# A change to a kernel

A Trainium2 kernel in raw Bass. Each change is traced through the code before it is run; then its result is given, and at the end why.

## The inputs

The reference program's inputs, by name, type and shape:

~~~text
x: float32 [3125, 256]
src: int32 [50000]
dst: int32 [50000]
edge_weight1: float32 [50000, 1]
L0_gnn_mW1: float32 [513, 256]
L0_gnn_mb1: float32 [256]
L0_gnn_ln_g: float32 [256]
L0_gnn_ln_b: float32 [256]
L0_gnn_mW2: float32 [256, 256]
L0_gnn_mb2: float32 [256]
L0_gnn_uW1: float32 [512, 256]
L0_gnn_ub1: float32 [256]
L0_gnn_uW2: float32 [256, 256]
L0_gnn_ub2: float32 [256]
L0_mix_Wqkv: float32 [1536, 256]
L0_mix_Wout: float32 [256, 512]
L0_mix_bout: float32 [256]
L0_ffn_gamma: float32 [256]
L0_ffn_beta: float32 [256]
L0_ffn_Wr: float32 [256, 8]
L0_ffn_br: float32 [8]
L0_ffn_W1: float32 [8, 256, 512]
L0_ffn_b1: float32 [8, 512]
L0_ffn_W2: float32 [8, 512, 256]
L0_ffn_b2: float32 [8, 256]
~~~

## The kernel

This version passes the check below. Parts that the changes do not touch are left out, as marked.

~~~python
import concourse.bass as bass
from concourse import mybir
from contextlib import ExitStack
F32 = mybir.dt.float32
F32R = mybir.dt.float32r
F16 = mybir.dt.float16
I32 = mybir.dt.int32
U32 = mybir.dt.uint32
U16 = mybir.dt.uint16
ALU = mybir.AluOpType
ACT = mybir.ActivationFunctionType
AX = mybir.AxisListType
EPS = 1e-5
ROUND = 12582912.0
RSQRT_MAGIC = 1597463007
class Steps:
    def __init__(self, engine, semaphore):
        self.engine, self.semaphore, self.count, self.turns = engine, semaphore, 0, None
    def did(self, instruction):
        instruction.then_inc(self.semaphore, 1)
        self.count += 1
    def join(self):
        self.engine.wait_ge(self.semaphore, self.count if self.turns is None else self.turns + self.count)
# ... lines 24 to 28 left out
def gps_layer(nc, x, src, dst, edge_weight1, mW1, mb1, ln_g, ln_b, mW2, mb2, uW1, ub1, uW2, ub2,
# ... lines 30 to 32 left out
    NP = 125
    NB = N // NP
    EC = E // NP
    KD = D // 128
    G = 2
# ... lines 38 to 46 left out
    UNITS = ((E + NB * GROUPS * (CHUNK - 1)) // CHUNK + NB * (UNIT_CHUNKS - 1)) // UNIT_CHUNKS
# ... lines 48 to 55 left out
    NE, _, HID = W1.shape
    HC = HID // 128
    TOPK = 2
    SLOT_TILES = (TOPK * N + NE * 127) // 128
    KT = TOPK * NB
# ... lines 61 to 68 left out
    with ctx:
        def sem(name):
            return ctx.enter_context(nc.semaphore(name))
# ... lines 72 to 76 left out
        def at(name, shape, dt, owner, byte=0):
            return nc.alloc_sbuf_tensor_at(name, shape, dt, offset=place[owner] + byte)
# ... lines 79 to 83 left out
        def inside(name, shape, dt, owner):
            t = at(name, shape, dt, owner, filled[owner])
            filled[owner] += nbytes(shape, dt)
            assert filled[owner] <= size_of[owner], (owner, name, filled[owner])
            return t
        NODE = NB * D * 4
# ... lines 90 to 100 left out
        res = at("res_t", [128, NB, D], F32, "res")
# ... lines 102 to 139 left out
        assert 2 * NODE >= 2 * GC * 4 * (128 + 4 * PLACES) + GC * 4 * PLACES
# ... lines 141 to 143 left out
        lane_e, place_e, dst_e, row_e = (at(n, [128, EC], F32, "work", 1600 * i)
                                         for i, n in enumerate(("lane_e_t", "place_e_t", "dst_e_t", "row_e_t")))
        w_hi_e, w_lo_e = (at(n, [128, EC], F32R, "work", 1600 * (4 + i)) for i, n in enumerate(("w_hi_e_t", "w_lo_e_t")))
        sort_sb = at("sort_sb_t", [128, GROUPS, RUNS, CHUNK, 4], F32, "edges")
        table_in = at("table_in_t", [128, LOADS, 512], F32, "work", 20480)
        bias_bc = at("bias_bc_t", [128, D], F32, "work", 32768)
        bout_bc = at("bout_bc_t", [128, D], F32, "work", 33792)
        wkv_nat = at("wkv_nat_t", [128, 2 * QC, D], F32, "work", 20480)
        wout_nat = at("wout_nat_t", [128, KD, NQ], F32, "work", 28672)
        dst_stage = [at(f"dst_stage{i}", [128, D], F32, "work", 1024 * i) for i in range(2)]
        kv_sq = at("kv_sq_t", [128, 2 * NQ], F32, "work", 2048)
        k_n = [at(f"k_n{i}", [128, NQ], F32, "work", 6144 + 2048 * i) for i in range(2)]
        v_n = [at(f"v_n{i}", [128, NQ], F32, "work", 10240 + 2048 * i) for i in range(2)]
        msg1 = at("msg1_t", [128, TURN, G, D], F32, "work")
        hotT = at("hotT_t", [128, 2, UE], F32R, "work", 20480)
        msg1n = at("msg1n_t", [128, 2, G, D], F32, "work", 22528)
        SPLIT = (KD * G - 1) * 128
        msg1T_hi = at("msg1T_hi_t", [128, 2, SPLIT], F32R, "work", 26624)
# ... lines 162 to 172 stand in the diff
        w2_rest = at("w2_rest_t", [128, NE, HC, D], F32R, "blocks")
        w2_lead = at("w2_lead_t", [128, NE, HC, D], F32R, "weights")
        b2_bc = at("b2_bc_t", [128, NE, D], F32, "blocks", 32768)
        slot_x = [at(f"slot_x{i}", [128, D], F32, "work", 1024 * i) for i in range(4)]
        slot_xT = [at(f"slot_xT{i}", [128, KD, 128], F32, "work", 4096 + 1024 * i) for i in range(2)]
        slot_h = [at(f"slot_h{i}", [128, HID], F32, "work", 6144 + 2048 * i) for i in range(2)]
        slot_hT = [at(f"slot_hT{i}", [128, HC, 128], F32R, "work", 10240 + 2048 * i) for i in range(2)]
        slot_hR = [at(f"slot_hR{i}", [128, HC, 128], F32R, "work", 24576 + 2048 * i) for i in range(2)]
        slot_y = [at(f"slot_y{i}", [128, D], F32, "work", 14336 + 1024 * i) for i in range(2)]
        slot_z = [at(f"slot_z{i}", [128, D], F32, "work", 16384 + 1024 * i) for i in range(2)]
        sum_a = at("sum_a_t", [128, N * D // 128], F32, "res")
        sum_b = at("sum_b_t", [128, N * D // 128], F32, "work")
        BATCH = 5
        tile_hot = at("tile_hot", [128, 2, BATCH, SLOT_TILES], F32, "work", NODE + 4480)
        tile_val = at("tile_val", [128, 2, BATCH, 2, SLOT_TILES], F32, "work", NODE)
        w = lambda n, s, t=F32: inside(n, s, t, "weights")
# ... lines 189 to 191 left out
        hot = at("hot_t", [128, TURN, G, 128], F32R, "weights", filled["weights"])
        wkvT = w("wkvT", [128, KD, 2 * NQ])
        wq_nat = w("wq_nat", [128, QC, D])
        ident_r = at("ident_r", [128, 128], F32R, "weights", filled["weights"] - 2048)
        w2_hi = at("w2_hi_t", [128, KD, D], F32R, "weights", filled["weights"])
# ... lines 197 to 207 left out
        earlier = s("earlier", [128, 128])
        ones = s("ones", [128, 128])
# ... lines 210 to 219 left out
        logit0 = s("logit0", [128, NE])
        eps2_col = s("eps2_col", [128, 1])
# ... lines 222 to 224 left out
        meanvar = s("meanvar", [128, NB, 2])
        rstd = s("rstd", [128, NB])
# ... lines 227 to 230 left out
        wmean = at("wmean", [128, KD * 2 * HEADS], F32, "work", 15360)
        lb_bc = at("lb_bc_t", [128, KD, 128], F32, "work", 17408)
        shift = at("shift_t", [128, D], F32, "work", 18432)
        beta_bc = at("beta_bc_t", [128, KD, 128], F32, "work", 14336)
# ... lines 235 to 240 left out
        nw_t = s("nw_t", [128, 2, G])
        place["w2c_raw"], size_of["w2c_raw"], filled["w2c_raw"] = place["weights"] + 4096, 2048, 0
        e = lambda n, sh, t=F32: inside(n, sh, t, "w2c_raw")
        est = e("est", [128, TURN, G, 6])
        emv = e("emv", [128, TURN, G, 2])
        nw_y = e("nw_y", [128, TURN, G])
        nw_b = e("nw_b", [128, TURN, G])
        nw_v = e("nw_v", [128, 2, G])
        nw_s = e("nw_s", [128, 2, G])
# ... lines 250 to 257 stand in the diff
        top_e = at("top_e", [128, NB, 8], U32, "edges", 6400)
        top_f = inside("top_f", [128, TOPK, NB], F32, "late")
        slot_i = inside("slot_i", [128, TOPK, NB], I32, "late")
# ... lines 261 to 267 stand in the diff
        e_til = inside("e_til", [128, NE], F32, "late")
        e_end = inside("e_end", [128, NE], F32, "late")
        e_le = at("e_le", [1, SLOT_TILES, NE], F32, "edges", 0)
        tile_f = inside("tile_f", [1, SLOT_TILES], F32, "late")
        tile_e = inside("tile_e", [1, SLOT_TILES], I32, "late")
        lane_hot = inside("lane_hot", [128, 2, BATCH, 128], F32, "late")
        slot_q = inside("slot_q", [128, 2, KT], I32, "late")
        lane_f = inside("lane_f", [128, KT], F32, "late")
        slot_t = inside("slot_t", [128, KT], F32, "late")
        from_row = inside("from_row", [128, SLOT_TILES], I32, "late")
        to_row = inside("to_row", [128, SLOT_TILES], I32, "late")
        no_token = inside("no_token", [128, SLOT_TILES], F32, "late")
        gate = inside("gate", [128, SLOT_TILES + 2], F32, "late")
        gate_now = inside("gate_now", [128, 4], F32, "late")
        ps = ctx.enter_context(nc.psum_tensor("ps", [128, 8, 512], F32))
        def bank(b, n=512, rows=128, first=0):
            return ps[0:rows, b, first:first + n]
        edges_in, x_in, mw1_in, bw_in = sem("edges_in"), sem("x_in"), sem("mw1_in"), sem("bw_in")
        wmix_in, small_in, upd_w_in, uw1_in = sem("wmix_in"), sem("small_in"), sem("upd_w_in"), sem("uw1_in")
        zeros_out, recs_in = sem("zeros_out"), sem("recs_in")
        consts, fills, sort_consts = sem("consts"), sem("fills"), sem("sort_consts")
        dve_step, act_step, pool_step = sem("dve_step"), sem("act_step"), sem("pool_step")
        wT_ps, wT_sb = sem("wT_ps"), sem("wT_sb")
        src_in, onehot_ok, place_ps, placed, prep_ps, prep_ok = (sem(n) for n in (
# ... lines 292 to 294 left out
        reached_ok, sort_in, sort_ps, sort_ok, chunk_ps, chunk_ok = (sem(n) for n in (
            "reached_ok", "sort_in", "sort_ps", "sort_ok", "chunk_ps", "chunk_ok"))
        scattered, table_ps = sem("scattered"), sem("table_ps")
        table_sb = sem("table_sb")
        var_ok, sd_ok, xn_ok, xnT_ps, xnT_sb = sem("var_ok"), sem("sd_ok"), sem("xn_ok"), sem("xnT_ps"), sem("xnT_sb")
        pads_ok, tab_ps, tab_sb, dst_sb = sem("pads_ok"), sem("tab_ps"), sem("tab_sb"), sem("dst_sb")
        dst_out = [sem(f"dst_out{i}") for i in range(2)]
        kv_ps, sq_sb, v_sb, ss_ok, kvsd_ok, kn_ok, dots_ps = (sem(n) for n in (
            "kv_ps", "sq_sb", "v_sb", "ss_ok", "kvsd_ok", "kn_ok", "dots_ps"))
        wrg_ok, router_ps, logit0_ok, hpre_ps, mixed_ps, mixed_ok, hpre_sb = (sem(n) for n in (
            "wrg_ok", "router_ps", "logit0_ok", "hpre_ps", "mixed_ps", "mixed_ok", "hpre_sb"))
        wkv_centered, diag_ok, mixP_ps, mixP_sb, mixG_ps, mixG_sb = (sem(n) for n in (
            "wkv_centered", "diag_ok", "mixP_ps", "mixP_sb", "mixG_ps", "mixG_sb"))
        row_in = [sem(f"row_in{k}") for k in range(TURN)]
        hot_ready, hotT_ps, hotT_sb, pre_ps, pre_sb, msg1_sb, msg1n_sb = (sem(n) for n in (
            "hot_ready", "hotT_ps", "hotT_sb", "pre_ps", "pre_sb", "msg1_sb", "msg1n_sb"))
        hot_weight, rstd_ok, newton_step = sem("hot_weight"), sem("rstd_ok"), sem("newton_step")
        msg1T_ps, msg1T_sb, msg1T_lo_sb, w2_split, msg2_ps, msg2_sb, sum_ps, sum_sb = (sem(n) for n in (
            "msg1T_ps", "msg1T_sb", "msg1T_lo_sb", "w2_split", "msg2_ps", "msg2_sb", "sum_ps", "sum_sb"))
        aggT_ps, aggT_sb, hid_ps, hid_pre, hid_sb, upd_ps, x2_ok = (sem(n) for n in (
            "aggT_ps", "aggT_sb", "hid_ps", "hid_pre", "hid_sb", "upd_ps", "x2_ok"))
        var2_ok, sd2_ok, rstd2_ok, xm_ok, x2T_ps, x2T_sb, logit_ps = (sem(n) for n in (
# ... lines 317 to 322 stand in the diff
        slot_in = [sem(f"slot_in{k}") for k in range(4)]
        added = [sem(f"added{i}") for i in range(2)]
        total_zero, gate_ok, sz_sb = sem("total_zero"), sem("gate_ok"), sem("sz_sb")
        sum_in, sum_ok = [sem(f"sum_in{g}") for g in range(5)], sem("sum_ok")
        sxT_ps, sxT_sb, sh_ps, sh_pre, sh_sb, shT_ps, shT_lead, shT_sb, sy_ps, sy_sb = (sem(n) for n in (
            "sxT_ps", "sxT_sb", "sh_ps", "sh_pre", "sh_sb", "shT_ps", "shT_lead", "shT_sb", "sy_ps", "sy_sb"))
        w2_lead_ok, w2_rest_ok = sem("w2_lead_ok"), sem("w2_rest_ok")
        stored = sem("stored")
# ... lines 331 to 333 left out
        CH = [list(range(t, min(t + 4, NB))) for t in range(0, NB, 4)]
        LAST = UNITS + 9
        PEEL = (UNITS // TURN - 1) * TURN
        def here(m, count):
            return not isinstance(m, int) or 0 <= m < count
# ... lines 339 to 346 left out
        def after(engine, semaphore, count):
            if not isinstance(count, int) or count > 0:
                engine.wait_ge(semaphore, count)
# ... lines 350 to 374 left out
        def flat(t):
# ... lines 376 to 379 left out
        def _(sp):
# ... lines 381 to 386 left out
            sp.dma_start(res[0:NP], x.rearrange("(p t) d -> p t d", p=NP)).then_inc(x_in, 16)
# ... lines 388 to 430 left out
            sp.dma_start(totals[0][0:N].rearrange("(p t) d -> p t d", p=NP), res[0:NP]).then_inc(total_in, 16)
            for i in range(2):
                sp.wait_ge(added[i], 8 * SLOT_TILES)
            for g in range(5):
                F = slice(PART * g, PART * (g + 1))
                sp.dma_start(sum_a[:, F], flat(totals[0])[:, F]).then_inc(sum_in[g], 16)
            for g in range(5):
                F = slice(PART * g, PART * (g + 1))
                sp.wait_ge(sum_ok, g + 1)
                sp.dma_start(flat(out)[:, F], sum_a[:, F]).then_inc(stored, 16)
            sp.wait_ge(stored, 80)
        @block.gpsimd
        def _(pool):
# ... lines 444 to 459 left out
            pool.memset(eps2_col[:], EPS * EPS).then_inc(consts, 1)
# ... lines 461 to 509 left out
            def edge_group(i, turn=TURN):
                for k in range(turn):
                    half = k // HALF
                    if k % HALF == 0:
                        some = min(HALF, turn - k)
                        for q in range(k, k + some):
                            after(pool, row_in[q], 32 * i)
                        st.did(pool.tensor_copy(stage_idx[:, half, 0:G * some],
                                                recs[:, bass.ds(G * (TURN * i + k), G * some), 0]))
                        st.join()
                    after(pool, msg1n_sb, TURN * (i - 1) + k + 1)
# ... lines 521 to 531 left out
                st.enter(i, 2, 2 + TURN)
                edge_group(i)
            st.leave(UNITS // TURN - 2)
            if UNITS % TURN:
# ... lines 536 to 549 stand in the diff
                    pool.indirect_dma_start(
                        out=slot_x[n % 4][:], out_offset=None, in_=xm_table,
                        in_offset=bass.IndirectOffsetOnAxis(from_row[:, n:n + 1], 0)).then_inc(slot_in[n % 4], 16)
            AHEAD = 8
# ... lines 554 to 558 left out
            for n in range(SLOT_TILES):
                pool.wait_ge(sz_sb, n + 1)
                after(pool, added[n % 2], 16 * (n // 2))
# ... lines 562 to 566 left out
        def _(pe):
            def turn(out_, in_, rows):
                return pe.transpose(out_, in_, ident[0:rows, 0:rows])
# ... lines 570 to 728 left out
            pe.wait_ge(hpre_sb, len(CH))
            blk = {}
            def edge_step(n, k):
# ... lines 732 to 782 left out
                if here(m_, UNITS):
# ... lines 784 to 788 left out
                    m.then_inc(sum_ps, 1)
# ... lines 790 to 793 left out
            def turn_sums(c):
                if c >= 1:
                    pe.wait_ge(aggT_sb, c)
                for k in range(KD):
                    for i, t in enumerate(CH[c]):
                        m = turn(bank(k, NP, first=i * NP), agg[0:NP, t, k * 128:k * 128 + 128], NP)
                m.then_inc(aggT_ps, 1)
            def hidden(c):
# ... lines 802 to 804 left out
                for f in range(KD):
                    for k in range(KD):
                        m = pe.matmul(bank(2 + f, len(CH[c]) * NP), uw1_sb[:, KD + k, f * 128:f * 128 + 128],
                                      aggT[c % 2][:, k, 0:len(CH[c]), :], start=(k == 0), stop=(k == KD - 1))
                m.then_inc(hid_ps, 1)
            def turn_x2(t):
                pe.wait_ge(x2_ok, t + 1)
                if t >= 1:
                    pe.wait_ge(x2T_sb, t)
                for k in range(KD):
                    m = turn(bank(6, NP, first=k * NP), res[0:NP, t, k * 128:k * 128 + 128], NP)
# ... lines 816 to 821 stand in the diff
                m.then_inc(logit_ps, 1)
            turn_sums(0)
            hidden(0)
            for c, blocks in enumerate(CH):
                if c + 1 < len(CH):
# ... lines 827 to 829 left out
                for i, t in enumerate(blocks):
                    if t >= 2:
                        pe.wait_ge(x2_ok, t - 1)
                    for f in range(KD):
                        m = pe.matmul(bank(4 + t % 2, D, rows=NP), hidT[c % 2][:, f, i, :], uw2_sb[:, f, :],
# ... lines 835 to 837 left out
                        turn_x2(t - 1)
                    if t >= 2:
                        route(t - 2)
            turn_x2(NB - 1)
# ... lines 842 to 850 stand in the diff
                    m = pe.matmul(bank(5, 2 * SLOT_TILES), lane_hot[0:NP, g % 2, c, :],
                                  tile_val[0:NP, g % 2, c].rearrange("p v s -> p (v s)"),
# ... lines 853 to 859 stand in the diff
                load_experts(mybir.EngineType.PE, ex, n, k)
                m_ = n
                if here(m_, SLOT_TILES):
                    pe.wait_ge(sxT_sb, m_ + 1)
                    after(pe, sh_pre, m_ - 1)
# ... lines 865 to 870 left out
                if here(m_, SLOT_TILES):
                    pe.wait_ge(slot_in[(k + 1) % 4], 16 * ((m_ - (k + 1) % 4) // 4) + 16 if isinstance(m_, int)
                               else (m_ - (k + 1) % 4) * 4 + 16)
                    after(pe, sxT_sb, m_)
# ... lines 875 to 878 left out
                if here(m_, SLOT_TILES):
                    pe.wait_ge(sh_sb, m_ + 1)
                    after(pe, shT_sb, m_ - 1)
                    for c in range(HC):
                        m = turn(bank(3 + (k + 1) % 2, 128, first=c * 128),
                                 slot_h[(k + 1) % 2][:, c * 128:c * 128 + 128], 128)
                    m.then_inc(shT_ps, 1)
# ... lines 886 to 891 stand in the diff
                        pe.matmul(bank(5 + k % 2, D), slot_hT[k % 2][:, c, :], w(w2_lead, c), start=(c == 0), stop=False)
                        pe.matmul(bank(5 + k % 2, D), slot_hT[k % 2][:, c, :], w(w2_rest, c), start=False, stop=False)
                        m = pe.matmul(bank(5 + k % 2, D), slot_hR[k % 2][:, c, :], w(w2_lead, c), start=False,
                                      stop=(c == HC - 1))
                    m.then_inc(sy_ps, 1)
            steps(pe, slots_step, -1, SLOT_TILES + 2, 2, SLOT_TILES // 4 - 1, 4)
        def stage_dst(act, t):
# ... lines 899 to 901 left out
            act.activation(dst_stage[t % 2][0:NP, :], bank(4 + t % 2, D, rows=NP), ACT.Copy).then_inc(dst_sb, 1)
        @block.scalar
        def _(act):
            A = act.activation
            act.wait_ge(wT_ps, 1)
            A(wkvT[:, 0, :], ps[:, 4:6, :].rearrange("p a n -> p (a n)"), ACT.Copy).then_inc(wT_sb, 1)
            act.wait_ge(wT_ps, 2)
            A(wkvT[:, 1, :], ps[:, 2:4, :].rearrange("p a n -> p (a n)"), ACT.Copy).then_inc(wT_sb, 1)
            act.wait_ge(wT_ps, 3)
            A(woutT[:].rearrange("p j n -> p (j n)"), ps[:, 0:2, :].rearrange("p a n -> p (a n)"), ACT.Copy)\
# ... lines 912 to 914 left out
            def reach(g):
                if g >= 2:
                    act.wait_ge(chunk_ps, g - 1)
                A(reached[0:NB + 1, g % 2], run_of[0:NB + 1], ACT.Sign, bias=group_o[0:NB + 1, g:g + 1]).then_inc(act_step, 1)
# ... lines 919 to 930 left out
            A(rstd[0:NP], meanvar[0:NP, :, 1], ACT.Sqrt, bias=eps_col[0:NP, :]).then_inc(sd_ok, 1)
# ... lines 932 to 938 left out
            for t in range(NB):
# ... lines 940 to 943 left out
                A(kv_sq[0:NP, :], ps[0:NP, b:b + 2, :].rearrange("p a n -> p (a n)"), ACT.Square).then_inc(sq_sb, 1)
                if t >= 2:
                    act.wait_ge(dots_ps, t - 1)
                A(v_n[t % 2][0:NP, :], ps[0:NP, b + 1, :], ACT.Copy).then_inc(v_sb, 1)
                act.wait_ge(ss_ok, t + 1)
                A(kv_ss[0:NP, :], kv_ss[0:NP, :], ACT.Sqrt, bias=eps_col[0:NP, :], scale=1.0 / HD).then_inc(kvsd_ok, 1)
# ... lines 950 to 952 left out
            for c in range(KD):
                act.wait_ge(mixG_ps, c + 1)
                A(mixG[:, c, :], bank(2 + c, D), ACT.Copy, scale=1.0 / N).then_inc(mixG_sb, 1)
# ... lines 956 to 968 left out
            def edge_step(n, k):
                m_ = n - 6
                if here(m_, UNITS):
# ... lines 972 to 974 left out
                    A(msg1T_f[:, k % 2], bank(3 + k % 2, 128, first=SPLIT), ACT.Copy).then_inc(msg1T_sb, 1)
                m_ = n - 5
                kk = (k - 5) % TURN
                if here(m_, UNITS):
                    act.wait_ge(rstd_ok, m_ // 2 + 1 if isinstance(m_, int) else pairs + (k - 5) // 2 + 1)
                    after(act, msg1T_ps, m_ - 1)
                    for j in range(G):
                        m = A(msg1n[:, (k + 1) % 2, j, :], msg1[:, kk, j, :], ACT.Identity,
                              bias=nw_b[:, kk, j:j + 1], scale=nw_y[:, kk, j:j + 1])
# ... lines 984 to 991 left out
                if here(m_, UNITS):
                    act.wait_ge(hotT_ps, m_ + 1)
                    after(act, pre_ps, m_ - 1)
                    A(hotT[0:HR, (k + 1) % 2, :], bank(0, UE, rows=HR), ACT.Copy).then_inc(hotT_sb, 1)
                if here(n, UNITS):
                    act.wait_ge(pre_sb, n + 1)
                    v = msg1[:, k].rearrange("p j n -> p (j n)")
                    A(v, v, ACT.Silu).then_inc(msg1_sb, 1)
# ... lines 1000 to 1008 left out
            def copy_sums(c):
# ... lines 1010 to 1012 left out
                A(aggT[c % 2][:, :, 0:len(CH[c]), :].rearrange("p k i n -> p k (i n)"), ps[:, 0:2, 0:len(CH[c]) * NP],
                  ACT.Copy).then_inc(aggT_sb, 1)
            def copy_x2(t):
                act.wait_ge(x2T_ps, t + 1)
# ... lines 1017 to 1022 stand in the diff
                    copy_sums(c + 1)
                act.wait_ge(hid_pre, c + 1)
                v = hidT[c % 2][:, :, 0:len(blocks), :]
                A(v, v, ACT.Silu).then_inc(hid_sb, 1)
# ... lines 1027 to 1039 stand in the diff
            for e in range(NE):
                A(w2_lead[:, e], w2_sb[:, e], ACT.Copy).then_inc(w2_lead_ok, 1)
            def slots_step(n, k):
                m_ = n - 3
                if here(m_, SLOT_TILES):
                    act.wait_ge(sy_sb, m_ + 1)
                    if k == 1:
                        after(act, gate_ok, n // 4 if isinstance(n, int) else group)
                    after(act, added[(k + 1) % 2], 8 * (m_ - (k + 1) % 2))
                    A(slot_z[(k + 1) % 2][:], slot_y[(k + 1) % 2][:], ACT.Copy,
                      scale=gate_now[:, (k + 3) % 4:(k + 3) % 4 + 1]).then_inc(sz_sb, 1)
                m_ = n + 1
                if here(m_, SLOT_TILES):
                    act.wait_ge(sxT_ps, m_ + 1)
                    after(act, sh_ps, m_ - 1)
                    for c in range(KD):
                        m = A(slot_xT[(k + 1) % 2][:, c, :], bank(0, 128, first=c * 128), ACT.Identity,
                              bias=beta_col[:, c:c + 1], scale=gamma_col[:, c:c + 1])
                    m.then_inc(sxT_sb, 1)
                m_ = n - 1
                if here(m_, SLOT_TILES):
                    act.wait_ge(shT_ps, m_ + 1)
                    after(act, sy_ps, m_ - 1)
                    A(slot_hT[(k + 1) % 2][:].rearrange("p c n -> p (c n)"), bank(3 + (k + 1) % 2), ACT.Copy)\
                        .then_inc(shT_lead, 1)
                if here(n, SLOT_TILES):
                    act.wait_ge(sh_pre, n + 1)
                    A(slot_h[k % 2][:], slot_h[k % 2][:], ACT.Gelu).then_inc(sh_sb, 1)
# ... lines 1068 to 1077 left out
            for g in range(5):
                F = slice(PART * g, PART * (g + 1))
                act.dma_start(sum_b[:, F], flat(totals[1])[:, F]).then_inc(sum_in[g], 16)
        @block.vector
        def _(dve):
            st = Steps(dve, dve_step)
            def step(ins):
                st.did(ins)
                st.join()
# ... lines 1087 to 1111 left out
            dve.tensor_copy(nw_t[B, 0, 0:1], group_k[B, 0:1]).then_inc(prep_ok, 1)
# ... lines 1113 to 1116 left out
            dve.tensor_copy(nw_t[B, 0, 0:1], unit_n[B]).then_inc(prep_ok, 1)
# ... lines 1118 to 1130 left out
            dve.scalar_tensor_tensor(group_d[C], units.broadcast_to([NB + 1, GROUPS]), float(UNIT_CHUNKS), group_c[C],
                                     ALU.mult, ALU.add).then_inc(prep_ok, 1)
            step(dve.tensor_tensor(unit_e[B], units[B], unit_n[B], ALU.add))
            dve.tensor_scalar(unit_le[B], iota[B, 0:UNITS], unit_e[B], None, ALU.is_ge).then_inc(prep_ok, 1)
            for b in range(NB):
                dve.wait_ge(place_ps, b + 1)
                after(dve, placed, b)
                dve.copy_predicated(place_f[R], onehot[R, b, :].bitcast(U16), bank(b % 4, EC, rows=NP)).then_inc(placed, 1)
                if b == 4:
                    dve.wait_ge(prep_ps, RUNS_D_PS)
                    step(dve.tensor_copy(group_n[C], bank(7, GROUPS, rows=NB + 1, first=352)))
                    dve.tensor_copy(nw_t[C, 0, 0:1], group_n[C, 0:1]).then_inc(prep_ok, 1)
                    dve.wait_ge(prep_ps, UNITS_PS)
                    step(dve.tensor_scalar(unit_blk[:], bank(6, UNITS, rows=1), float(NB - 1), None, ALU.min))
                    dve.memset(nw_t[:], 1.0).then_inc(prep_ok, 1)
# ... lines 1146 to 1182 left out
            dve.memset(nw_t[:], 0.0).then_inc(wrg_ok, 1)
# ... lines 1184 to 1192 left out
            dve.memset(nw_t[:], 0.0).then_inc(logit0_ok, 1)
            step(dve.memset(xnT[:, :, :, NP:128], 0.0))
            dve.memset(nw_t[:], 0.0).then_inc(pads_ok, 1)
# ... lines 1196 to 1205 left out
            dve.tensor_copy(nw_t[R, 0, 0:1], meanvar[R, 0, 0:1]).then_inc(var_ok, 1)
# ... lines 1207 to 1210 left out
            for t in range(NB):
                dve.tensor_scalar(xn[R, t, :], res[R, t, :], meanvar[R, t, 0:1], rstd[R, t:t + 1],
                                  ALU.subtract, ALU.mult).then_inc(xn_ok, 1)
# ... lines 1214 to 1222 left out
            dve.tensor_tensor(heads, heads, wmean[:].unsqueeze(2).broadcast_to([128, KD * 2 * HEADS, HD]),
                              ALU.subtract).then_inc(wkv_centered, 1)
            dve.wait_ge(upd_w_in, 48)
            step(dve.tensor_tensor(bias_bc[:], bias_bc[:], bout_bc[:], ALU.add))
            for t in range(NB):
# ... lines 1228 to 1239 left out
                dve.tensor_tensor(k_n[t % 2][R].rearrange("p (h d) -> p h d", d=HD),
                                  ps[R, b, :].rearrange("p (h d) -> p h d", d=HD),
                                  kv_rs[R].unsqueeze(2).broadcast_to([NP, HEADS, HD]), ALU.mult).then_inc(kn_ok, 1)
# ... lines 1243 to 1251 left out
            for t in range(NB):
                dve.wait_ge(mixed_ps, t + 1)
                dve.tensor_tensor(res[R, t, :], res[R, t, :], bank(t % 2, D, rows=NP), ALU.add).then_inc(mixed_ok, 1)
# ... lines 1255 to 1283 left out
            def edge_step(n, k, turn_rows):
# ... lines 1285 to 1290 left out
                if here(m_, UNITS):
                    after(dve, sum_ps, m_ - TURN + 1)
                    rows = recs[:, bass.ds(G * m_, G), 1:2]
                    dve.tensor_tensor(hot[:, kk, :, 0:NP], iota[:, 1:NP + 1].unsqueeze(1).broadcast_to([128, G, NP]),
                                      rows.broadcast_to([128, G, NP]), ALU.is_equal).then_inc(hot_ready, 1)
# ... lines 1296 to 1301 left out
                if here(m_, UNITS):
                    dve.wait_ge(sum_ps, m_ + 1)
                    after(dve, sum_sb, m_)
                    a = agg[0:NP, bass.ts(blk[k], 1), :].rearrange("p a n -> p (a n)")
                    dve.tensor_tensor(a, a, bank(7, D, rows=NP), ALU.add).then_inc(sum_sb, 1)
# ... lines 1307 to 1340 left out
            step(dve.tensor_tensor(w2_lo[:], w2c[:], w2_hi[:].bitcast(F32), ALU.subtract))
# ... lines 1342 to 1354 left out
            def add_hidden(c):
                blocks = CH[c]
# ... lines 1357 to 1359 left out
                for f in range(KD):
                    m = dve.tensor_tensor(hidT[c % 2][:, f, 0:len(blocks), :],
                                          bank(2 + f, len(blocks) * NP).rearrange("p (i n) -> p i n", n=NP),
                                          xnT[:, blocks[0]:blocks[0] + len(blocks), f, 0:NP], ALU.add)
# ... lines 1364 to 1369 stand in the diff
            for c, blocks in enumerate(CH):
# ... lines 1371 to 1376 stand in the diff
                        dve.wait_ge(x2_ok, t)
                        if t >= 2:
                            st.join()
# ... lines 1380 to 1403 stand in the diff
                st.did(dve.tensor_copy(top_f[R, k, :], top_e[R, :, k]))
# ... lines 1405 to 1429 stand in the diff
                                   AX.X, ALU.add))
            flat_i = slot_i[R].rearrange("p k t -> p (k t)")
            step(dve.tensor_copy(flat_i, slot_f[R].rearrange("p k t -> p (k t)")))
            st.did(dve.tensor_scalar(slot_q[R, 0], flat_i, 127, None, ALU.bitwise_and))
            st.did(dve.tensor_scalar(slot_q[R, 1], flat_i, 7, None, ALU.logical_shift_right))
            st.join()
            st.did(dve.tensor_copy(lane_f[R], slot_q[R, 0]))
            st.did(dve.tensor_copy(slot_t[R], slot_q[R, 1]))
            dve.wait_ge(exp_ok, 1)
# ... lines 1439 to 1445 stand in the diff
                    dve.wait_ge(list_read, g - 1)
                C = slice(BATCH * g, BATCH * g + BATCH)
                wide = lambda v, n: v[R, C].unsqueeze(2).broadcast_to([NP, BATCH, n])
                dve.tensor_tensor(lane_hot[R, g % 2], iota[R, 0:128].unsqueeze(1).broadcast_to([NP, BATCH, 128]),
                                  wide(lane_f, 128), ALU.is_equal).then_inc(list_ok, 1)
                step(dve.tensor_tensor(tile_hot[R, g % 2], wide(slot_t, SLOT_TILES),
                                       iota[R, 0:SLOT_TILES].unsqueeze(1).broadcast_to([NP, BATCH, SLOT_TILES]),
                                       ALU.is_equal))
                for v, value in enumerate((token, wgt_m)):
                    dve.tensor_tensor(tile_val[R, g % 2, :, v], tile_hot[R, g % 2], wide(value, SLOT_TILES), ALU.mult)                       .then_inc(list_ok, 1)
            step(dve.tensor_tensor(e_le[:], e_end[0:1].unsqueeze(1).broadcast_to([1, SLOT_TILES, NE]),
                                   iota[0:1, 0:SLOT_TILES].unsqueeze(2).broadcast_to([1, SLOT_TILES, NE]), ALU.is_le))
# ... lines 1458 to 1461 left out
            dve.wait_ge(list_read, KT // BATCH)
            listed = bank(5, 2 * SLOT_TILES)
            st.did(dve.tensor_scalar(from_row[:], listed[:, 0:SLOT_TILES], -1.0, 0.0, ALU.add, ALU.max))
            step(dve.tensor_scalar(no_token[:], listed[:, 0:SLOT_TILES], 0.0, spare_row[:], ALU.is_equal, ALU.mult))
# ... lines 1466 to 1468 left out
            st.join()
            dve.tensor_copy(gate_now[:], gate[:, 0:4]).then_inc(rows_ok, 1)
            for e in range(NE):
                dve.wait_ge(w2_lead_ok, e + 1)
                dve.tensor_tensor(w2_rest[:, e], w2_sb[:, e], w2_lead[:, e].bitcast(F32), ALU.subtract).then_inc(w2_rest_ok, 1)
# ... lines 1474 to 1476 left out
            def slots_step(n, k):
# ... lines 1478 to 1486 left out
                if here(m_, SLOT_TILES):
                    dve.wait_ge(shT_lead, m_ + 1)
                    after(dve, sy_ps, m_ - 1)
                    flat = lambda t: t[(k + 1) % 2][:].rearrange("p c n -> p (c n)")
# ... lines 1491 to 1527 left out
~~~

## The check

Each version is built for the chip and then run in the instruction-level simulator with its race detector on. The run must end, and the outputs must be finite and agree with the reference within bounds. A version can fail by a data race, a semaphore race, a deadlock, NaN or inf, wrong values, a read of memory that it has not written, or a refusal by the build. The simulator fills memory that was never written with NaN and refuses most reads of bytes that still belong to an earlier tile. The race detector takes semaphore waits and drains, with what follows from them, as order. Queue order serves between TensorE's matmuls and transposes, except in the row-tile case below; on another engine it does not order a compute instruction's write after an earlier compute instruction's read, whatever the distance. It also counts as data races, when nothing orders them, two engines on one PSUM bank and 32-partition quadrant, reads included; two matmuls from different row tiles of one tiling mode into one bank and quadrant; and two Pool instructions in which different Q7 cores both read or both write the same 16 partitions, the cores being counted from each operand's start partition. A wait on an engine's compute instruction covers its earlier compute instructions. Most reads of SBUF or PSUM bytes last written under another tensor's name are refused, padding included.

## Change 1, to the kernel above

~~~diff
--- before.py
+++ after.py
@@ -162,11 +162,10 @@
         msg1T_f = at("msg1T_f_t", [128, 2, 128], F32, "work", 29696)
         msg1T_lo = at("msg1T_lo_t", [128, 2, SPLIT], F32R, "weights")
         msg2 = at("msg2_t", [128, 2, G, D], F32, "work", 30720)
-        aggT = [at(f"aggT{i}", [128, KD, 4, NP], F32, "work", 4096 * i) for i in range(2)]
-        hidT = [at(f"hidT{i}", [128, KD, 4, NP], F32, "work", 8192 + 4096 * i) for i in range(2)]
+        aggT = [at(f"aggT{i}", [128, KD, 4, NP], F32, "weights", 4096 * i) for i in range(2)]
+        hidT = [at(f"hidT{i}", [128, KD, 4, NP], F32, "weights", 8192 + 4096 * i) for i in range(2)]
+        x2T = [at(f"x2T{i}", [128, KD, NP], F32, "weights", 16384 + 1024 * i) for i in range(2)]
         xm = at("xm_t", [128, NB, D], F32, "work")
-        x2T = [at(f"x2T{i}", [128, KD, NP], F32, "work", NODE + 1024 * i) for i in range(2)]
-        assert 8192 + 4096 * 2 <= NODE
         w1_sb = at("w1_sb_t", [128, NE, KD, HID], F32, "src_hi")
         b1_bc = at("b1_bc_t", [128, NE, HID], F32, "src_hi", 32768)
         w2_sb = at("w2_sb_t", [128, NE, HC, D], F32, "blocks")
@@ -250,8 +249,10 @@
         nw_1 = e("nw_1", [128, 2, G])
         nw_2 = e("nw_2", [128, 2, G])
         nw_i = e("nw_i", [128, 2, G], I32)
+        row_n = at("row_n", [128, NE], F32, "edges", 1600)
+        row_0 = at("row_0", [128, NE], F32, "edges", 1632)
+        minus_half = at("minus_half", [128, 4], F32, "edges", 1664)
         hot_k = at("hot_k", [128, NE, KT], F32, "edges")
-        hot_c = at("hot_c", [128, NE, KT], F32, "edges", 1600)
         hot_p = at("hot_p", [128, NE, KT], F32, "edges", 3200)
         logits = at("logits", [128, NB, NE], F32, "edges", 4800)
         top_v = at("top_v", [128, NB, NE], F32, "edges", 5600)
@@ -261,7 +262,7 @@
         slot_f = inside("slot_f", [128, TOPK, NB], F32, "late")
         wgt = inside("wgt", [128, TOPK, NB], F32, "late")
         wtmp = inside("wtmp", [128, NB], F32, "late")
-        nbias = inside("nbias", [128, NB], F32, "late")
+        nbias = at("nbias", [128, NB], F32, "edges", 1696)
         e_cum = inside("e_cum", [128, NE], F32, "late")
         e_cnt = inside("e_cnt", [128, NE], F32, "late")
         e_int = inside("e_int", [128, NE], I32, "late")
@@ -317,6 +318,7 @@
             "var2_ok", "sd2_ok", "rstd2_ok", "xm_ok", "x2T_ps", "x2T_sb", "logit_ps"))
         gap_ok, exp_ok, hotk_ok, route_ps, tile_ok = (sem(n) for n in (
             "gap_ok", "exp_ok", "hotk_ok", "route_ps", "tile_ok"))
+        logit_ok = sem("logit_ok")
         token_ok, xm_out, total_in, list_ok, list_read, list_ps, rows_ok = (sem(n) for n in (
             "token_ok", "xm_out", "total_in", "list_ok", "list_read", "list_ps", "rows_ok"))
         w1_in, w2_in = sem("w1_in"), sem("w2_in")
@@ -536,14 +538,25 @@
                 edge_group(UNITS // TURN, UNITS % TURN)
             for m in range(UNITS - LATER, UNITS):
                 edge_weights(m, m % TURN)
+            pool.wait_ge(sum_ps, UNITS)
+            pool.memset(minus_half[:], -0.5).then_inc(token_ok, 1)
+            pool.wait_ge(token_ok, 1)
             pool.iota(token[:], [[0, TOPK], [1, NB]], base=1, channel_multiplier=NB,
                       allow_small_or_imprecise_dtypes=True).then_inc(token_ok, 1)
             pool.iota(spare_row[:], [[0, 1]], base=N + 1, channel_multiplier=1,
                       allow_small_or_imprecise_dtypes=True).then_inc(token_ok, 1)
-            for g in range(5):
+            def store_rows(g):
                 pool.wait_ge(xm_ok, 5 * (g + 1))
                 pool.dma_start(xm_table.rearrange("(p t) d -> p t d", p=NP)[:, 5 * g:5 * g + 5, :],
                                xm[0:NP, 5 * g:5 * g + 5, :]).then_inc(xm_out, 16)
+            for c in range(len(CH)):
+                T = slice(CH[c][0], CH[c][-1] + 1)
+                pool.wait_ge(var2_ok, c + 1)
+                pool.tensor_tensor(rstd[0:NP, T], rstd[0:NP, T], minus_half[0:NP, 0:len(CH[c])], ALU.pow).then_inc(sd2_ok, 1)
+                if c >= len(CH) - 3:
+                    store_rows(c - len(CH) + 3)
+            for g in range(3, 5):
+                store_rows(g)
             def fetch(n):
                 if n < SLOT_TILES:
                     after(pool, sxT_ps, n - 3)
@@ -816,6 +829,7 @@
                 m.then_inc(x2T_ps, 1)
             def route(t):
                 pe.wait_ge(x2T_sb, t + 1)
+                after(pe, logit_ok, t)
                 for k in range(KD):
                     m = pe.matmul(bank(7, NE, rows=NP, first=t * NE), x2T[t % 2][:, k, :], wrc[:, k, :],
                                   start=(k == 0), stop=(k == KD - 1))
@@ -842,9 +856,9 @@
             route(NB - 2)
             route(NB - 1)
             pe.wait_ge(hotk_ok, 1)
-            flat = hot_k[0:NP].rearrange("p e m -> p (e m)")
-            pe.matmul(bank(3, NE * KT, rows=NP), earlier[0:NP, 0:NP], flat, start=True, stop=True)
-            pe.matmul(bank(4, NE * KT, rows=NP), ones[0:NP, 0:NP], flat, start=True, stop=True).then_inc(route_ps, 1)
+            pe.matmul(bank(3, NE, rows=NP), earlier[0:NP, 0:NP], row_n[0:NP, :], start=True, stop=True)
+            pe.matmul(bank(3, NE, rows=NP, first=NE), ones[0:NP, 0:NP], row_n[0:NP, :], start=True, stop=True)\
+              .then_inc(route_ps, 1)
             for g in range(KT // BATCH):
                 pe.wait_ge(list_ok, 3 * (g + 1))
                 for c in range(BATCH):
@@ -853,7 +867,6 @@
                                   start=(g == 0 and c == 0), stop=(g == KT // BATCH - 1 and c == BATCH - 1))
                 m.then_inc(list_read, 1)
             pe.wait_ge(w1_in, 16 * (NE + 1))
-            pe.wait_ge(w2_rest_ok, NE)
             pe.wait_ge(tile_ok, 1)
             ex = {}
             def slots_step(n, k):
@@ -886,6 +899,8 @@
                 m_ = n - 2
                 if here(m_, SLOT_TILES):
                     pe.wait_ge(shT_sb, m_ + 1)
+                    if isinstance(m_, int) and m_ == 0:
+                        pe.wait_ge(w2_rest_ok, NE)
                     after(pe, sy_sb, m_ - 1)
                     w = lambda t, c: t[:, bass.ts(ex["late", k], 1), c, :].rearrange("p a n -> p (a n)")
                     for c in range(HC):
@@ -1017,6 +1032,11 @@
                 if t >= 2:
                     act.wait_ge(logit_ps, t - 1)
                 A(x2T[t % 2][:].rearrange("p k n -> p (k n)"), bank(6, KD * NP), ACT.Copy).then_inc(x2T_sb, 1)
+            def copy_xm(c):
+                act.wait_ge(rstd2_ok, c + 1)
+                for t in CH[c]:
+                    A(xm[0:NP, t, :], res[0:NP, t, :], ACT.Identity, bias=nbias[0:NP, t:t + 1], scale=rstd[0:NP, t:t + 1])\
+                        .then_inc(xm_ok, 1)
             copy_sums(0)
             for c, blocks in enumerate(CH):
                 if c + 1 < len(CH):
@@ -1027,13 +1047,11 @@
                 for t in blocks:
                     if t >= 1:
                         copy_x2(t - 1)
+                if c >= 2:
+                    copy_xm(c - 2)
             copy_x2(NB - 1)
-            act.wait_ge(var2_ok, 1)
-            A(rstd[0:NP], meanvar[0:NP, :, 1], ACT.Sqrt, bias=eps2_col[0:NP, :], scale=1.0 + EPS).then_inc(sd2_ok, 1)
-            act.wait_ge(rstd2_ok, 1)
-            for t in range(NB):
-                A(xm[0:NP, t, :], res[0:NP, t, :], ACT.Identity, bias=nbias[0:NP, t:t + 1], scale=rstd[0:NP, t:t + 1])\
-                    .then_inc(xm_ok, 1)
+            copy_xm(len(CH) - 2)
+            copy_xm(len(CH) - 1)
             act.wait_ge(gap_ok, 1)
             A(wtmp[0:NP], wtmp[0:NP], ACT.Exp).then_inc(exp_ok, 1)
             act.wait_ge(w2_in, 16 * (NE + 1))
@@ -1364,6 +1382,28 @@
                     if f == 0:
                         st.did(m)
                 m.then_inc(hid_pre, 1)
+            def raw_logits(t):
+                if t >= 0:
+                    dve.wait_ge(logit_ps, t + 1)
+                    dve.tensor_copy(logits[R, t, :], bank(7, NE, rows=NP, first=t * NE)).then_inc(logit_ok, 1)
+            def spread_of(c):
+                T = slice(CH[c][0], CH[c][-1] + 1)
+                st.join()
+                dve.tensor_scalar(rstd[R, T], meanvar[R, T, 1], 1.0 + EPS, EPS * EPS, ALU.mult, ALU.add).then_inc(var2_ok, 1)
+            def pick(c):
+                blocks, n = CH[c], len(CH[c])
+                T = slice(blocks[0], blocks[-1] + 1)
+                dve.wait_ge(sd2_ok, c + 1)
+                dve.wait_ge(logit_ok, blocks[-1] + 1)
+                dve.scalar_tensor_tensor(nbias[R, T], meanvar[R, T, 0], -1.0, rstd[R, T], ALU.mult, ALU.mult)\
+                   .then_inc(rstd2_ok, 1)
+                step(dve.tensor_tensor(logits[R, T], logits[R, T], rstd[R, T].unsqueeze(2).broadcast_to([NP, n, NE]), ALU.mult))
+                step(dve.tensor_tensor(logits[R, T], logits[R, T], logit0[R].unsqueeze(1).broadcast_to([NP, n, NE]), ALU.add))
+                for t in blocks:
+                    st.did(dve.max(top_v[R, t, :], logits[R, t, :]))
+                st.join()
+                for t in blocks:
+                    st.did(dve.max_index(top_e[R, t, :], top_v[R, t, :], logits[R, t, :]))
             dve.wait_ge(mixed_ok, NB)
             dve.wait_ge(hpre_sb, len(CH))
             add_hidden(0)
@@ -1371,6 +1411,7 @@
                 if c + 1 < len(CH):
                     add_hidden(c + 1)
                 for t in blocks:
+                    raw_logits(t - 3)
                     dve.wait_ge(upd_ps, t + 1)
                     dve.tensor_tensor(res[R, t, :], res[R, t, :], bank(4 + t % 2, D, rows=NP), ALU.add).then_inc(x2_ok, 1)
                     if t >= 1:
@@ -1380,24 +1421,21 @@
                         st.did(dve.bn_stats(stats[R, t - 1, :], res[R, t - 1, :]))
                         if t >= 2:
                             st.did(dve.bn_aggr(meanvar[R, t - 2, :], stats[R, t - 2, :]))
+                if c >= 2:
+                    pick(c - 2)
+                if 1 <= c < len(CH) - 1:
+                    spread_of(c - 1)
             dve.wait_ge(x2_ok, NB)
             step(dve.bn_stats(stats[R, NB - 1, :], res[R, NB - 1, :]))
             for t in (NB - 2, NB - 1):
                 st.did(dve.bn_aggr(meanvar[R, t, :], stats[R, t, :]))
             st.join()
-            dve.tensor_copy(nw_t[R, 0, 0:1], meanvar[R, 0, 0:1]).then_inc(var2_ok, 1)
-            dve.wait_ge(sd2_ok, 1)
-            step(dve.reciprocal(rstd[R], rstd[R]))
-            dve.scalar_tensor_tensor(nbias[R], meanvar[R, :, 0], -1.0, rstd[R], ALU.mult, ALU.mult).then_inc(rstd2_ok, 1)
-            dve.wait_ge(logit_ps, NB)
-            step(dve.tensor_tensor(logits[R], bank(7, NB * NE, rows=NP).rearrange("p (t e) -> p t e", e=NE),
-                                   rstd[R].unsqueeze(2).broadcast_to([NP, NB, NE]), ALU.mult))
-            step(dve.tensor_tensor(logits[R], logits[R], logit0[R].unsqueeze(1).broadcast_to([NP, NB, NE]), ALU.add))
-            for t in range(NB):
-                st.did(dve.max(top_v[R, t, :], logits[R, t, :]))
-            st.join()
-            for t in range(NB):
-                st.did(dve.max_index(top_e[R, t, :], top_v[R, t, :], logits[R, t, :]))
+            spread_of(len(CH) - 2)
+            spread_of(len(CH) - 1)
+            for t in range(NB - 3, NB):
+                raw_logits(t)
+            pick(len(CH) - 2)
+            pick(len(CH) - 1)
             st.join()
             dve.tensor_tensor(wtmp[R], top_v[R, :, 1], top_v[R, :, 0], ALU.subtract).then_inc(gap_ok, 1)
             for k in range(TOPK):
@@ -1405,25 +1443,22 @@
             st.join()
             step(dve.tensor_tensor(hot_k[R], top_f[R].rearrange("p k t -> p (k t)").unsqueeze(1).broadcast_to([NP, NE, KT]),
                                    iota[R, 0:NE].unsqueeze(2).broadcast_to([NP, NE, KT]), ALU.is_equal))
-            dve.tensor_copy(nw_t[R, 0, 0:1], hot_k[R, 0, 0:1]).then_inc(hotk_ok, 1)
+            hk = hot_k[R].rearrange("p e m -> p (e m)")
+            hp = hot_p[R].rearrange("p e m -> p (e m)")
+            step(dve.tensor_tensor_scan(hp, hk, hk, 0.0, ALU.add, ALU.bypass))
+            st.did(dve.tensor_copy(row_n[R, 0:1], hot_p[R, 0:1, KT - 1]))
+            step(dve.tensor_tensor(row_n[R, 1:NE], hot_p[R, 1:NE, KT - 1], hot_p[R, 0:NE - 1, KT - 1], ALU.subtract))
+            dve.tensor_copy(nw_t[R, 0, 0:1], row_n[R, 0:1]).then_inc(hotk_ok, 1)
+            step(dve.scalar_tensor_tensor(row_0[R], hot_p[R, :, KT - 1], 1.0, row_n[R], ALU.add, ALU.subtract))
             dve.wait_ge(route_ps, 1)
-            hc = hot_c[R].rearrange("p e m -> p (e m)")
-            step(dve.tensor_copy(hc, bank(4, NE * KT, rows=NP)))
-            hp = hot_p[R].rearrange("p e m -> p (e m)")
-            step(dve.tensor_tensor_scan(hp, hc, hc, 0.0, ALU.add, ALU.bypass))
-            step(dve.tensor_copy(e_cum[R], hot_p[R, :, KT - 1]))
-            step(dve.tensor_copy(e_cnt[R, 0:1], e_cum[R, 0:1]))
-            step(dve.tensor_tensor(e_cnt[R, 1:NE], e_cum[R, 1:NE], e_cum[R, 0:NE - 1], ALU.subtract))
-            step(dve.tensor_tensor(e_cum[R], e_cum[R], e_cnt[R], ALU.subtract))
-            step(dve.tensor_scalar(e_cnt[R], e_cnt[R], 127.0, None, ALU.add))
+            step(dve.tensor_scalar(e_cnt[R], bank(3, NE, rows=NP, first=NE), 127.0, None, ALU.add))
             step(dve.tensor_copy(e_int[R], e_cnt[R]))
             step(dve.tensor_scalar(e_int[R], e_int[R], 7, None, ALU.logical_shift_right))
             step(dve.tensor_copy(e_til[R], e_int[R]))
             step(dve.tensor_tensor_scan(e_end[R], e_til[R], e_til[R], 0.0, ALU.add, ALU.bypass))
             step(dve.tensor_tensor(e_til[R], e_end[R], e_til[R], ALU.subtract))
-            step(dve.scalar_tensor_tensor(e_cum[R], e_til[R], 128.0, e_cum[R], ALU.mult, ALU.subtract))
-            step(dve.tensor_tensor(hp, hp, hc, ALU.subtract))
-            step(dve.tensor_tensor(hp, hp, bank(3, NE * KT, rows=NP), ALU.add))
+            step(dve.scalar_tensor_tensor(e_cum[R], e_til[R], 128.0, bank(3, NE, rows=NP), ALU.mult, ALU.add))
+            step(dve.tensor_tensor(e_cum[R], e_cum[R], row_0[R], ALU.subtract))
             step(dve.tensor_tensor(hot_p[R], hot_p[R], e_cum[R].unsqueeze(2).broadcast_to([NP, NE, KT]), ALU.add))
             step(dve.tensor_tensor(hot_p[R], hot_p[R], hot_k[R], ALU.mult))
             step(dve.tensor_reduce(slot_f[R].rearrange("p k t -> p (k t)"), hot_p[R].rearrange("p e m -> p m e"),
@@ -1439,7 +1474,7 @@
             step(dve.tensor_scalar(wgt[R, 0, :], wtmp[R], 1.0, None, ALU.add))
             step(dve.reciprocal(wgt[R, 0, :], wgt[R, 0, :]))
             step(dve.tensor_tensor(wgt[R, 1, :], wgt[R, 0, :], wtmp[R], ALU.mult))
-            dve.wait_ge(token_ok, 2)
+            dve.wait_ge(token_ok, 3)
             wgt_m = wgt[:].rearrange("p k t -> p (k t)")
             for g in range(KT // BATCH):
                 if g >= 2:
~~~

### Trace

1. The hunks in order.
- `aggT`, `hidT`, `x2T` move from "work" to "weights", bytes 0 to 18432.
- `row_n`, `row_0`, `minus_half` and `nbias` take "edges" 1600 to 1796; `hot_c` goes.
- New semaphore `logit_ok`.
- Pool: wait on `sum_ps`, memset of `minus_half`, seven `ALU.pow` steps, interleaved `store_rows`.
- PE: `route` waits on `logit_ok`; the routing matmuls shrink to two in bank 3; the `w2_rest_ok` wait moves into `slots_step`.
- Act: `copy_xm(c)` per chunk replaces Sqrt and the 25-step loop.
- DVE: `raw_logits`, `spread_of`, `pick`; new slot arithmetic; `token_ok` wait 2 becomes 3.

2. Sizes. `top_e` at 6400 after `top_v` at 5600 fits NB = 25, NE = 8, so `CH` has 7 chunks, six of 4 and one of 1. KT = 50, `hot_k` is 1600 bytes, NODE = 25600. `aggT` is 2·4·125·4 = 4000 bytes in a 4096 pitch, `hidT` the same, `x2T` 1000 in 1024. `row_n` 1600–1632, `row_0` 1632–1664, `minus_half` 1664–1680, `nbias` 1696–1796 do not overlap one another or `hot_p` at 3200.

3. Does the move into "weights" hit live data? The printed occupants are edge-phase ones or earlier: `msg1T_lo`, `hot`, `w2c_raw` at 4096 to 6144, `wkvT`, `wq_nat`. `aggT` is written by Act after PE's `turn_sums(0)`, issued after the edge matmuls. PE therefore has finished with `hot` and `msg1T_lo`, and their producers finished before it. `hidT` is written after `hid_ps`. The homes of `uw1_sb`, `uw2_sb` and `wrc` are left out. Later, `w2_lead` at byte 0 covers all three buffers; Act writes it after `gap_ok`, and DVE reaches that only after `logit_ps` 25, so PE has read the last `hidT` and `x2T`. Closed on the printed lines.

4. `xm` now fills work 0 to 25600 while the update runs. Its former neighbours there in that phase were precisely `aggT`, `hidT` and `x2T` (from 25600), all gone. `msg1`, `hotT` and `msg1n` are edge-phase and their last readers precede `sum_ps` = UNITS. Closed.

5. Pool head: `minus_half` is written after `sum_ps` UNITS, so edge data is finished with. The Trainium skill says (GPSIMD Engine Reference) that consecutive Pool instructions are not a barrier between cores; `pool.wait_ge(token_ok, 1)` follows the memset, and no iota can have incremented before it. The count becomes 3 and DVE waits for 3. All pow operands start at partition 0, so cores match.

6. Is the pow legal? SBUF fp32 operands of shape [125, 4], the last [125, 1]; output equals the first input in place. The base is var·(1+EPS)+EPS², positive; the result equals the old reciprocal of Sqrt. Whether Pool takes `ALU.pow` between tensors the Trainium skill does not say; no printed line forbids it.

7. `spread_of(c-1)` at loop c: at c = 1 the last t is 7, and `bn_aggr` has reached t = 5, while chunk 0 needs t ≤ 3. At c = 5, t = 23, `bn_aggr` reaches 21, chunk 4 needs 19. `st.join()` opens `spread_of`. Chunks 5 and 6 come after the final join. `var2_ok` thus reaches 7, one per chunk, matching Pool's waits.

8. PSUM bank 7: PE writes `route(t)`, DVE reads slice t. A collision? `route(t)` waits `logit_ok` t, so reads 0 to t−1 are done; `raw_logits(t)` waits `logit_ps` t+1, and `route(t+1)` cannot write until that read ends. Closed by `after(pe, logit_ok, t)`.

9. Can that stall? DVE at t = 8 waits `logit_ps` 6, from `route(5)` in PE's iteration 7. That needs `x2T_sb` 6 (Act copies block 5 in chunk 1) and `logit_ok` 5, from `raw_logits(4)` at DVE's t = 7. `turn_x2(6)` before it needs `x2_ok` 7, already given. Tail: `raw_logits(21)` at t = 24 allows `route(22)`; `raw_logits(22)` after the loop allows `route(23)`, then `raw_logits(23)`, `route(24)`, `raw_logits(24)`. No cycle.

10. Act's `copy_xm(c-2)` sits before the next `copy_sums`. At c = 2 it waits `rstd2_ok` 1 from DVE `pick(0)` at the end of chunk 2; that needs `sd2_ok` 1 and `logit_ok` 4. DVE reaches it needing block 11's update only, which rests on earlier Act work. Then Act goes on to `copy_sums(4)` for DVE's next `add_hidden`. At c = 6, `pick(4)` needs `sd2_ok` 5.

11. Pool stores: `store_rows(0)` follows the fifth pow and waits `xm_ok` 5, given by `copy_xm(1)` at Act c = 3. `store_rows(1)` follows the sixth and waits 10, met by `copy_xm(2)`; `store_rows(2)` waits 15, met by `copy_xm(3)`. Pow 7, needed by `pick(6)`, is held up only by `xm_ok` 10, long since attainable. `xm_out` still gets five stores.

12. `pick`: `logit_ok` orders the copied logits, `sd2_ok` orders Pool's rstd, steps join the multiply and add, a join stands between `max` and `max_index`, and the final join precedes `top_v` and `top_e` use. `nbias` is written before `rstd2_ok`, on which Act waits.

13. Slot values. The scan of `hot_k` gives inclusive counts per partition; `row_n[e]` is the partition's count. Matmul with `earlier` gives earlier partitions' counts, with `ones` the totals. `row_0` = prefix before e, plus 1. So slot = 128·tile start + earlier + inclusive − prefix − 1: zero based and unique per expert. Order within an expert differs from before, but token, gate and index use the same slot. Both matmuls open a group in bank 3 at columns 0–7 and 8–15. The Trainium skill's PSUM page says `first_mm` clears bits, not data, and each group is one matmul, so the first result stays. Each DVE read takes one PSUM input.

14. `e_le` at edges 0 is 56·8·4 = 1792 bytes on partition 0, over `row_n`, `row_0`, `minus_half` and most of `nbias`. PE's read of `row_n` ends before `route_ps`; Pool's pow before `sd2_ok` 7; Act's `nbias` reads precede the Exp, and DVE waits `exp_ok` first. DVE's own reads are joined. Nothing reads those names afterwards.

15. Moved `w2_rest_ok`: both `w2_lead` and `w2_rest` are read only in the `m_ = n - 2` block. `m_ == 0` means n = 2; the body of `steps` is left out, but other counts such as `n // 4` against `group` and `after(act, gate_ok, ...)` fit a register loop starting later. Banks 5 and 6 are touched only past that wait; DVE's bank 3 reads precede `tile_ok`.

16. Weighing: no certain fault stands. The riskiest new access is bank 7 shared by PE and DVE, closed by `after(pe, logit_ok, t)`. What remains open is Pool's pow and the unseen tenants of "weights". The forecast is a pass.

Verdict before the run: it passes the check (chance of passing: 75 in 100).

### Result

The version passed the check. It also gave the right result on a Trainium2 chip.

## Why change 1 passed

A near version failed with a data race:

~~~text
RaceCondition: Single-core race (core 0)
WRITE(aggT0_118) without proper synchronization with prior op WRITE(xm_t_122) which is Activation instruction #1785, but this WRITE is only synchronized with Activation instructions through #1783.
Prior Instruction I-7695 : ACT Activation wait:S[rstd2_ok]>=1 out=[dt.float32@xm_t_122_set:[[6400, 125], [1, 256]]] in=[dt.float32@res_t_49_set:[[6400, 125], [1, 256]], dt.float32@nbias_223_set:[[25, 125], [1, 1]], dt.float32@rstd_185_set:[[25, 125], [1, 1]], 0] func=ActivationFunctionType.Identity  update:S[xm_ok]++1
[cut]
~~~

From that version to this one:

~~~diff
--- before.py
+++ after.py
@@ -163,9 +163,8 @@
         msg1T_lo = at("msg1T_lo_t", [128, 2, SPLIT], F32R, "weights")
         msg2 = at("msg2_t", [128, 2, G, D], F32, "work", 30720)
-        aggT = [at(f"aggT{i}", [128, KD, 4, NP], F32, "work", 4096 * i) for i in range(2)]
-        hidT = [at(f"hidT{i}", [128, KD, 4, NP], F32, "work", 8192 + 4096 * i) for i in range(2)]
+        aggT = [at(f"aggT{i}", [128, KD, 4, NP], F32, "weights", 4096 * i) for i in range(2)]
+        hidT = [at(f"hidT{i}", [128, KD, 4, NP], F32, "weights", 8192 + 4096 * i) for i in range(2)]
+        x2T = [at(f"x2T{i}", [128, KD, NP], F32, "weights", 16384 + 1024 * i) for i in range(2)]
         xm = at("xm_t", [128, NB, D], F32, "work")
-        x2T = [at(f"x2T{i}", [128, KD, NP], F32, "work", NODE + 1024 * i) for i in range(2)]
-        assert 8192 + 4096 * 2 <= NODE
         w1_sb = at("w1_sb_t", [128, NE, KD, HID], F32, "src_hi")
         b1_bc = at("b1_bc_t", [128, NE, HID], F32, "src_hi", 32768)
@@ -1425,5 +1424,5 @@
                 if c >= 2:
                     pick(c - 2)
-                if c >= 1:
+                if 1 <= c < len(CH) - 1:
                     spread_of(c - 1)
             dve.wait_ge(x2_ok, NB)
@@ -1432,4 +1431,5 @@
                 st.did(dve.bn_aggr(meanvar[R, t, :], stats[R, t, :]))
             st.join()
+            spread_of(len(CH) - 2)
             spread_of(len(CH) - 1)
             for t in range(NB - 3, NB):
~~~

The weak point is `xm`, which Act now fills chunk by chunk while the update loop is still running. At `c = 2` Act issues `copy_xm(0)`, writing blocks 0 to 3, bytes 0 to 4096 of "work". At `c = 3` it issues `copy_sums(4)`, which writes `aggT[0]`.

In the near version `aggT[0]` also lay at byte 0 of "work". The message names that pair: `aggT0` written against the `xm_t` write of Activation #1785, which carries `wait:S[rstd2_ok]>=1` and so is the first of `copy_xm(0)`. The later write was ordered only through #1783. The check's text gives the rule: without a wait or drain, queue order does not serve on an engine other than TensorE.

More than order was at stake. By the code, the sums would overwrite `xm` rows that `store_rows(0)` sends out only after `xm_ok` 5; that wrong result was not run.

The line that removes this race is `aggT = [at(f"aggT{i}", ..., "weights", 4096 * i) ...]`, with `hidT` and `x2T` moved likewise, so `xm` shares no bytes with them. The other lines that differ mend a second fault, which the message does not report: in the near version `spread_of(5)` ran at `c = 6`, when `bn_aggr` had reached only block 22, while chunk 5 needs block 23. In the kernel before the change the overlap was harmless: Act wrote `xm` only after the whole loop, behind `act.wait_ge(rstd2_ok, 1)`.

The trace in hindsight. Step 4 decided it: `aggT` and `hidT` have left `xm`'s bytes. It is false in counting `x2T` among the neighbours there: that buffer began at `NODE`, byte 25600, where `xm` ends.

Step 15 is false at "read only in the `m_ = n - 2` block": DVE also reads `w2_lead` to form `w2_rest`. It is false again at "touched only past that wait": the list matmuls write bank 5 and `turn_x2` writes bank 6 earlier. DVE's read of `listed` precedes its `w2_rest_ok` increments, so the moved wait still covers it.

Step 11 is false at "held up only by xm_ok 10": pow 7 also waits for `var2_ok` 7.

Step 6 guessed that Pool takes `ALU.pow`; the simulator and chip passes settle this use. Steps 3 and 15 rested on left-out lines, the tenants of "weights" and the body of `steps`; the pass shows no fault there. Step 3's list of printed occupants is also incomplete: `ident_r` and `w2_hi` are printed in "weights" too.

To carry over. When a change starts filling a buffer earlier, inside a loop, check which scratch tensors at the same bytes that loop still writes, including those written by the same Activation queue.
